# Reordering of the attention step on TensorE, ScalarE and VectorE: second-norm transposes, output projection, exponentials and router logits

A Trainium2 kernel in raw Bass, reviewed for correctness before it was run.

## The reference

~~~python
import numpy as np
import jax
import jax.numpy as jnp
def _softmax(x, axis=-1):
    return jax.nn.softmax(x, axis=axis)
def _gelu(x):
    return jax.nn.gelu(x, approximate=True)
def _silu(x):
    return jax.nn.silu(x)
def _sigmoid(x):
    return jax.nn.sigmoid(x)
def _layernorm(x, axis=-1, eps=1e-05):
    m = jnp.mean(x, axis=axis, keepdims=True)
    v = jnp.var(x, axis=axis, keepdims=True)
    return (x - m) / jnp.sqrt(v + eps)
def _scatter_add(tgt, idx, src, axis=0):
    return tgt.at[idx].add(src)
def _segment_sum(src, seg, n):
    return jax.ops.segment_sum(src, seg, n)
kernel_name = 'mk_flamingo_gated_d2_seqx_r4_644b22'
def setup_inputs(seed: int=0):
    np.random.seed(seed)
    _w = jnp.asarray
    def _rec_inputs():
        import jax
        import jax.numpy as jnp
        _rk = jax.random.key(seed)
        x = -0.0002928 + 1 * jax.random.normal(jax.random.fold_in(_rk, 1), (8, 256, 256), jnp.float32)
        _lenS = 256 - jax.random.randint(jax.random.fold_in(_rk, 7), (8,), 0, max(1, 256 // 4) + 1, jnp.int32)
        _lenS2 = 77 - jax.random.randint(jax.random.fold_in(_rk, 8), (8,), 0, max(1, 77 // 4) + 1, jnp.int32)
        _ctx_1024P = jax.random.normal(jax.random.fold_in(_rk, 11), (8, 16, 256), jnp.float32)
        _ctx_1024c = jax.random.dirichlet(jax.random.fold_in(_rk, 511), 0.3 * jnp.ones((16,), jnp.float32), (8, 77))
        _ctx_1024t = jnp.einsum('bsk,bkd->bsd', _ctx_1024c, _ctx_1024P)
        _ctx_1024t = _ctx_1024t * jax.lax.rsqrt(jnp.mean(jnp.square(_ctx_1024t)) + 1e-12) * 0.953939
        ctx_1024 = 4.13588e-05 + 0.999923 * (_ctx_1024t + 0.3 * jax.random.normal(jax.random.fold_in(_rk, 611), (8, 77, 256), jnp.float32))
        _g = jax.random.normal(jax.random.fold_in(_rk, 9001), (2, 2), jnp.float32)
        _g = jnp.sign(_g) * jnp.maximum(jnp.abs(_g), 1.0) + (_g == 0) * 1.0
        g_xattn = _g[0]
        g_ffn = _g[1]
        return (x, ctx_1024, g_xattn, g_ffn)
    x, ctx_1024, g_xattn, g_ffn = _rec_inputs()
    def _L0_xattn_setup():
        import jax, jax.numpy as jnp
        import numpy as np
        HIDDEN = 256
        NUM_HEADS = 16
        HEAD_DIM = HIDDEN // NUM_HEADS
        key = jax.random.key(seed)
        k1, k2, k3, k4, k5, k6 = jax.random.split(key, 6)
        B, SQ, SKV = (4, 256, 512)
        s = HIDDEN ** (-0.5)
        return {'xq': jax.random.normal(k1, (B, SQ, HIDDEN), jnp.float32), 'xkv': jax.random.normal(k2, (B, SKV, HIDDEN), jnp.float32), 'Wq': jax.random.normal(k3, (HIDDEN, HIDDEN), jnp.float32) * s, 'Wkv': jax.random.normal(k4, (2 * HIDDEN, HIDDEN), jnp.float32) * s, 'Wout': jax.random.normal(k5, (HIDDEN, HIDDEN), jnp.float32) * s, 'bout': jax.random.normal(k6, (HIDDEN,), jnp.float32) * 0.01}
    _L0_xattn_all = _L0_xattn_setup()
    _L0_xattn_in = {k: v for k, v in _L0_xattn_all.items() if k in ('Wq', 'Wkv', 'Wout', 'bout')}
    del _L0_xattn_all
    def _L0_ffn_setup():
        import jax, jax.numpy as jnp
        import numpy as np
        D_MODEL = 256
        D_FF = 704
        N_EXPERTS = 8
        key = jax.random.key(seed)
        k_in, k1, k2, k3 = jax.random.split(key, 4)
        scale = 0.02
        inputs = jax.random.normal(k_in, (4, N_EXPERTS * 512, D_MODEL), dtype=jnp.float32)
        w1 = jax.random.normal(k1, (N_EXPERTS, D_MODEL, D_FF), dtype=jnp.float32) * scale
        w3 = jax.random.normal(k3, (N_EXPERTS, D_MODEL, D_FF), dtype=jnp.float32) * scale
        w2 = jax.random.normal(k2, (N_EXPERTS, D_FF, D_MODEL), dtype=jnp.float32) * scale
        return {'inputs': inputs, 'w1': w1, 'w3': w3, 'w2': w2}
    _L0_ffn_all = _L0_ffn_setup()
    _L0_ffn_in = {k: v for k, v in _L0_ffn_all.items() if k in ('w1', 'w3', 'w2')}
    del _L0_ffn_all
    def _L1_xattn_setup():
        import jax, jax.numpy as jnp
        import numpy as np
        import math
        D_MODEL = 256
        NUM_HEADS = 16
        D_K = D_MODEL // NUM_HEADS
        def _split_heads(x):
            B, S, D = x.shape
            return x.reshape(B, S, NUM_HEADS, D_K).transpose(0, 2, 1, 3)
        key = jax.random.key(seed)
        ks = jax.random.split(key, 11)
        B, S, D = (2, 512, D_MODEL)
        scale = 1.0 / math.sqrt(D)
        inp = {'Q': jax.random.normal(ks[0], (B, S, D), jnp.float32), 'K': jax.random.normal(ks[1], (B, S, D), jnp.float32), 'V': jax.random.normal(ks[2], (B, S, D), jnp.float32), 'W_q': jax.random.normal(ks[3], (D, D), jnp.float32) * scale, 'b_q': jax.random.normal(ks[4], (D,), jnp.float32) * scale, 'W_k': jax.random.normal(ks[5], (D, D), jnp.float32) * scale, 'b_k': jax.random.normal(ks[6], (D,), jnp.float32) * scale, 'W_v': jax.random.normal(ks[7], (D, D), jnp.float32) * scale, 'b_v': jax.random.normal(ks[8], (D,), jnp.float32) * scale, 'W_o': jax.random.normal(ks[9], (D, D), jnp.float32) * scale, 'b_o': jax.random.normal(ks[10], (D,), jnp.float32) * scale}
        return inp
    _L1_xattn_all = _L1_xattn_setup()
    _L1_xattn_in = {k: v for k, v in _L1_xattn_all.items() if k in ('W_q', 'b_q', 'W_k', 'b_k', 'W_v', 'b_v', 'W_o', 'b_o')}
    del _L1_xattn_all
    def _L1_ffn_setup():
        import jax, jax.numpy as jnp
        import numpy as np
        import math
        D_MODEL = 256
        D_FF = 1024
        NUM_EXPERTS = 8
        NUM_SHARED = 1
        E_ROUTED = NUM_EXPERTS - NUM_SHARED
        TOP_K = 2
        CAP_FACTOR = 1.25
        B, S = (4, 512)
        T = B * S
        CAPACITY = math.ceil(CAP_FACTOR * T * TOP_K / E_ROUTED)
        SHARED_SCALE = 1.0
        def _layernorm(x, g, b, eps=1e-05):
            mu = jnp.mean(x, axis=-1, keepdims=True)
            var = jnp.mean((x - mu) ** 2, axis=-1, keepdims=True)
            return (x - mu) * jax.lax.rsqrt(var + eps) * g + b
        key = jax.random.key(seed)
        ks = jax.random.split(key, 10)
        s = 0.02
        return {'x': jax.random.normal(ks[0], (B, S, D_MODEL), dtype=jnp.float32), 'ln_g': jnp.ones((D_MODEL,), jnp.float32), 'ln_b': jnp.zeros((D_MODEL,), jnp.float32), 'Wr': jax.random.normal(ks[1], (D_MODEL, E_ROUTED), jnp.float32) * s, 'W1': jax.random.normal(ks[2], (E_ROUTED, D_MODEL, D_FF), jnp.float32) * s, 'W3': jax.random.normal(ks[3], (E_ROUTED, D_MODEL, D_FF), jnp.float32) * s, 'W2': jax.random.normal(ks[4], (E_ROUTED, D_FF, D_MODEL), jnp.float32) * s, 'W1s': jax.random.normal(ks[5], (D_MODEL, D_FF), jnp.float32) * s, 'W3s': jax.random.normal(ks[6], (D_MODEL, D_FF), jnp.float32) * s, 'W2s': jax.random.normal(ks[7], (D_FF, D_MODEL), jnp.float32) * s}
    _L1_ffn_all = _L1_ffn_setup()
    _L1_ffn_in = {k: v for k, v in _L1_ffn_all.items() if k in ('ln_g', 'ln_b', 'Wr', 'W1', 'W3', 'W2', 'W1s', 'W3s', 'W2s')}
    del _L1_ffn_all
    return {'x': x, 'ctx_1024': ctx_1024, 'g_xattn': g_xattn, 'g_ffn': g_ffn, 'L0_xattn_Wq': _L0_xattn_in['Wq'], 'L0_xattn_Wkv': _L0_xattn_in['Wkv'], 'L0_xattn_Wout': _L0_xattn_in['Wout'], 'L0_xattn_bout': _L0_xattn_in['bout'], 'L0_ffn_w1': _L0_ffn_in['w1'], 'L0_ffn_w3': _L0_ffn_in['w3'], 'L0_ffn_w2': _L0_ffn_in['w2'], 'L1_xattn_W_q': _L1_xattn_in['W_q'], 'L1_xattn_b_q': _L1_xattn_in['b_q'], 'L1_xattn_W_k': _L1_xattn_in['W_k'], 'L1_xattn_b_k': _L1_xattn_in['b_k'], 'L1_xattn_W_v': _L1_xattn_in['W_v'], 'L1_xattn_b_v': _L1_xattn_in['b_v'], 'L1_xattn_W_o': _L1_xattn_in['W_o'], 'L1_xattn_b_o': _L1_xattn_in['b_o'], 'L1_ffn_ln_g': _L1_ffn_in['ln_g'], 'L1_ffn_ln_b': _L1_ffn_in['ln_b'], 'L1_ffn_Wr': _L1_ffn_in['Wr'], 'L1_ffn_W1': _L1_ffn_in['W1'], 'L1_ffn_W3': _L1_ffn_in['W3'], 'L1_ffn_W2': _L1_ffn_in['W2'], 'L1_ffn_W1s': _L1_ffn_in['W1s'], 'L1_ffn_W3s': _L1_ffn_in['W3s'], 'L1_ffn_W2s': _L1_ffn_in['W2s']}
def reference(x, ctx_1024, g_xattn, g_ffn, L0_xattn_Wq, L0_xattn_Wkv, L0_xattn_Wout, L0_xattn_bout, L0_ffn_w1, L0_ffn_w3, L0_ffn_w2, L1_xattn_W_q, L1_xattn_b_q, L1_xattn_W_k, L1_xattn_b_k, L1_xattn_W_v, L1_xattn_b_v, L1_xattn_W_o, L1_xattn_b_o, L1_ffn_ln_g, L1_ffn_ln_b, L1_ffn_Wr, L1_ffn_W1, L1_ffn_W3, L1_ffn_W2, L1_ffn_W1s, L1_ffn_W3s, L1_ffn_W2s):
    import jax
    import jax.numpy as jnp
    def _L0_xattn_ref(xq, xkv, Wq, Wkv, Wout, bout):
        import jax, jax.numpy as jnp
        import numpy as np
        HIDDEN = 256
        NUM_HEADS = 16
        HEAD_DIM = HIDDEN // NUM_HEADS
        B, SQ, H = xq.shape
        SKV = xkv.shape[1]
        scale = HEAD_DIM ** (-0.5)
        q = (xq @ Wq.T).reshape(B, SQ, NUM_HEADS, HEAD_DIM)
        kv = (xkv @ Wkv.T).reshape(B, SKV, 2, NUM_HEADS, HEAD_DIM)
        k, v = (kv[:, :, 0], kv[:, :, 1])
        att = jax.nn.softmax(jnp.einsum('bxhd,byhd->bhxy', q, k) * scale, axis=-1)
        x = jnp.einsum('bhxy,byhd->bxhd', att, v).reshape(B, SQ, H)
        return x @ Wout.T + bout
    def _L0_ffn_ref(inputs, w1, w3, w2):
        import jax, jax.numpy as jnp
        import numpy as np
        D_MODEL = 256
        D_FF = 704
        N_EXPERTS = 8
        B, T, D = inputs.shape
        E = w1.shape[0]
        C = T // E
        x = inputs.reshape(B, E, C, D)
        gate = jnp.einsum('becd,edf->becf', x, w1)
        up = jnp.einsum('becd,edf->becf', x, w3)
        h = jax.nn.silu(gate) * up
        out = jnp.einsum('becf,efd->becd', h, w2)
        return out.reshape(B, T, D)
    def _L1_xattn_ref(Q, K, V, W_q, b_q, W_k, b_k, W_v, b_v, W_o, b_o):
        import jax, jax.numpy as jnp
        import numpy as np
        import math
        D_MODEL = 256
        NUM_HEADS = 16
        D_K = D_MODEL // NUM_HEADS
        def _split_heads(x):
            B, S, D = x.shape
            return x.reshape(B, S, NUM_HEADS, D_K).transpose(0, 2, 1, 3)
        q = _split_heads(Q @ W_q.T + b_q)
        k = _split_heads(K @ W_k.T + b_k)
        v = _split_heads(V @ W_v.T + b_v)
        scores = jnp.einsum('bhqd,bhkd->bhqk', q, k) / jnp.sqrt(jnp.float32(D_K))
        probs = jax.nn.softmax(scores, axis=-1)
        out = jnp.einsum('bhqk,bhkd->bhqd', probs, v)
        B, H, S, dk = out.shape
        out = out.transpose(0, 2, 1, 3).reshape(B, S, H * dk)
        return out @ W_o.T + b_o
    def _L1_ffn_ref(x, ln_g, ln_b, Wr, W1, W3, W2, W1s, W3s, W2s):
        import jax, jax.numpy as jnp
        import numpy as np
        import math
        D_MODEL = 256
        D_FF = 1024
        NUM_EXPERTS = 8
        NUM_SHARED = 1
        E_ROUTED = NUM_EXPERTS - NUM_SHARED
        TOP_K = 2
        CAP_FACTOR = 1.25
        B, S = (4, 512)
        T = B * S
        CAPACITY = math.ceil(CAP_FACTOR * T * TOP_K / E_ROUTED)
        SHARED_SCALE = 1.0
        def _layernorm(x, g, b, eps=1e-05):
            mu = jnp.mean(x, axis=-1, keepdims=True)
            var = jnp.mean((x - mu) ** 2, axis=-1, keepdims=True)
            return (x - mu) * jax.lax.rsqrt(var + eps) * g + b
        Bx, Sx, D = x.shape
        Tn = Bx * Sx
        h = _layernorm(x, ln_g, ln_b).reshape(Tn, D)
        logits = h @ Wr
        top_vals, top_idx = jax.lax.top_k(logits, TOP_K)
        gates = jax.nn.softmax(top_vals, axis=-1)
        idx = top_idx.T.reshape(-1)
        gat = gates.T.reshape(-1)
        tok = jnp.tile(jnp.arange(Tn), TOP_K)
        onehot = jax.nn.one_hot(idx, E_ROUTED, dtype=jnp.int32)
        pos = jnp.sum(jnp.cumsum(onehot, axis=0) * onehot, axis=-1) - 1
        keep = pos < CAPACITY
        pos_c = jnp.where(keep, pos, CAPACITY)
        xe = jnp.zeros((E_ROUTED, CAPACITY, D), h.dtype).at[idx, pos_c].set(h[tok], mode='drop')
        a = jnp.einsum('ecd,edf->ecf', xe, W1)
        b = jnp.einsum('ecd,edf->ecf', xe, W3)
        ye = jnp.einsum('ecf,efd->ecd', jax.nn.silu(a) * b, W2)
        out_slots = ye[jnp.clip(idx, 0, E_ROUTED - 1), jnp.clip(pos_c, 0, CAPACITY - 1)]
        out_slots = out_slots * (gat * keep.astype(gat.dtype))[:, None]
        routed = jnp.zeros((Tn, D), h.dtype).at[tok].add(out_slots)
        shared = jax.nn.silu(h @ W1s) * (h @ W3s) @ W2s
        out = routed + SHARED_SCALE * shared
        return out.reshape(Bx, Sx, D)
    x = x + jnp.tanh(g_xattn[0]) * _L0_xattn_ref(_layernorm(x, axis=-1), ctx_1024, L0_xattn_Wq, L0_xattn_Wkv, L0_xattn_Wout, L0_xattn_bout)
    x = x + jnp.tanh(g_ffn[0]) * _L0_ffn_ref(_layernorm(x, axis=-1), L0_ffn_w1, L0_ffn_w3, L0_ffn_w2)
    x = x + jnp.tanh(g_xattn[1]) * _L1_xattn_ref(_layernorm(x, axis=-1), ctx_1024, ctx_1024, L1_xattn_W_q, L1_xattn_b_q, L1_xattn_W_k, L1_xattn_b_k, L1_xattn_W_v, L1_xattn_b_v, L1_xattn_W_o, L1_xattn_b_o)
    x = x + jnp.tanh(g_ffn[1]) * _L1_ffn_ref(_layernorm(x, axis=-1), L1_ffn_ln_g, L1_ffn_ln_b, L1_ffn_Wr, L1_ffn_W1, L1_ffn_W3, L1_ffn_W2, L1_ffn_W1s, L1_ffn_W3s, L1_ffn_W2s)
    return x
_drawn_inputs = setup_inputs
def setup_inputs(seed=0):
    import zlib
    import numpy as np
    out = dict(_drawn_inputs(seed))
    spreads = {'g_ffn': (-1.0, 0.6), 'L1_ffn_ln_g': (1.0, 0.6), 'L1_ffn_ln_b': (0.0, 0.8)}
    factors = {'L0_xattn_bout': 8.0,
     'L0_ffn_w1': 3.151,
     'L0_ffn_w3': 3.123,
     'L0_ffn_w2': 3.11,
     'L1_xattn_b_q': 4.65,
     'L1_xattn_b_k': 8.0,
     'L1_ffn_Wr': 3.819,
     'L1_ffn_W1': 3.352,
     'L1_ffn_W3': 3.322,
     'L1_ffn_W2': 3.318}
    for name, (base, spread) in spreads.items():
        noise = np.random.default_rng([zlib.crc32(name.encode()), seed]).standard_normal(out[name].shape)
        drawn = base * np.exp(spread * noise) if base else spread * noise
        out[name] = jnp.asarray(drawn.astype(out[name].dtype))
    for name, factor in factors.items():
        out[name] = (out[name] * factor).astype(out[name].dtype)
    return out
~~~

## The kernel before

This version passed the check below.

Parts that the change does not touch are left out, as marked.

~~~python
from contextlib import ExitStack
import numpy as np
import concourse.bass as bass
from concourse import mybir
ALU = mybir.AluOpType
ACT = mybir.ActivationFunctionType
F32 = mybir.dt.float32
F32R = mybir.dt.float32r
I32 = mybir.dt.int32
AX_X = mybir.AxisListType.X
P = 128
B, S, D = 8, 256, 256
KT = D // P
HALVES = S // P
T = B * HALVES
KV, H, HD = 77, 16, 16
HT = H // KT
SC = KV * HT
PT = -(-SC // P)
KP = PT * P // HT
ROW_TILES = 4
HG = HT // ROW_TILES
KC = KV * HG
VW = P + HT
HALF_KEYS = B * KV // 2
WARM = 9
VT = -(-B * KV // P)
V_GROUPS = (((0,), (1, 2), (3, 4)), ((4,), (0, 1), (2, 3)))
# ... lines 29 to 32 left out
FT = F1 // P
SLOTS = E1 * CAP
ROW = D + 1
XE_ROWS = 6144
NOWHERE = 8192
TT, TR = 6, CAP // 6
TR_EVEN = TR // 16 * 16
HC = CAP // 2
EPS = 1e-5
PIECE = 512
Q, K, V, O = range(4)
def flamingo_program(nc, x, ctx_t, attn_w, rows, cols, gates, router_w, w_first, w_second, xe, ye, v_d, out):
    with ExitStack() as scope:
        def sem(name):
            return scope.enter_context(nc.semaphore(name))
        def psum(name, shape):
            return scope.enter_context(nc.psum_tensor(name, shape, F32))
# ... lines 50 to 55 left out
        xe = nc.dram_tensor("slot_rows", [XE_ROWS, ROW], F32, kind="Internal").ap()
# ... lines 57 to 181 left out
        stats2_done, mv2_done, eps2_done, rstd2_done, xn2_ready, xn2t_psum, stage_ready, hi_ready, lo_ready = (
            sem(n) for n in ("stats2_done", "mv2_done", "eps2_done", "rstd2_done", "xn2_ready", "xn2t_psum",
                             "stage_ready", "hi_ready", "lo_ready"))
        h_step = sem("h_step")
        logit_psum, logit_done = sem("logit_psum"), sem("logit_done")
        k_psum, kt_ready, kb_ready, q_psum, qt_ready = (sem(n) for n in ("k_psum", "kt_ready", "kb_ready", "q_psum", "qt_ready"))
        s_psum, max_done, sub_done, exp_done, recip_done = (
            sem(n) for n in ("s_psum", "max_done", "sub_done", "exp_done", "recip_done"))
        pt_psum, pt_ready, v_psum, v_ready, pv_psum, oq_ready, ot_psum, ot_ready, o_psum, x_new = (
            sem(n) for n in ("pt_psum", "pt_ready", "v_psum", "v_ready", "pv_psum", "oq_ready", "ot_psum", "ot_ready",
                             "o_psum", "x_new"))
        x_ffn, xb_done = sem("x_ffn"), sem("xb_done")
# ... lines 194 to 212 left out
        added, final, stored = sem("added"), sem("final"), sem("stored")
        def staged(layer, g):
            return g + 1 - layer
        HID_FREE = 2
# ... lines 217 to 219 left out
        SHARED_CHUNKS = B * S // PIECE
        EARLY = SHARED_CHUNKS - 1
        GU_SHARED = 0
        GU_ROUTED = GU_SHARED + FT * EARLY
        GU_LATE = GU_ROUTED + 2 * FT * E1
        STREAM = E1 + 2
        YR_FREE = 2
# ... lines 227 to 263 left out
        def _(sp):
# ... lines 265 to 272 left out
            def place_values(g, dt):
                v_g = v_d[bass.ds(g, 1), :, :].rearrange("a k n -> (a k) n")
                if not isinstance(g, int) or g > 0:
                    sp.wait_ge(pv_psum, KT * g - KT + 1 + dt)
                for h in range(HT):
# ... lines 278 to 280 left out
            def values_step(layer, b, n):
                g = b + B * layer
                early = layer == 0 and n is not None
                if early:
                    sp.wait_ge(v_out, values_stored(0, n + 1))
# ... lines 286 to 373 left out
            def load_slots(e):
                rows_e = xe[bass.ds(e * CAP, CAP), :] if not isinstance(e, int) else xe[e * CAP:(e + 1) * CAP, :]
                by_row = rows_e.rearrange("(j p) d -> p j d", p=TR)
                for r in (slice(0, TR_EVEN), slice(TR_EVEN, TR)):
# ... lines 378 to 413 left out
        def _(pe):
# ... lines 415 to 427 left out
            def norm_t(g):
# ... lines 429 to 431 left out
                transpose4(bank[0], xn).then_inc(xnt_psum, 1)
            def norm2_t(g):
                pe.wait_ge(xn2_ready, g + 1)
                transpose4(bank[0], xn2).then_inc(xn2t_psum, 1)
            def route_logits(g, o):
                pe.wait_ge(stage_ready, staged(1, g))
                for h in range(HALVES):
                    for kt in range(KT):
# ... lines 440 to 442 left out
            def scores(g, par, u, first):
                dt, qt = unit(g, u)
                if u == 2 or u == 0 and not first:
                    pe.wait_ge(sub_done, 4 * g + u)
                for hg in range(ROW_TILES):
# ... lines 448 to 451 left out
            def prob_transposes(g, u):
                pe.wait_ge(exp_done, 4 * g + u + 1)
                if not (isinstance(g, int) and g == 0 and u == 0):
                    pe.wait_ge(pt_ready, 8 * g + 2 * u)
                for grp, tiles in enumerate(((0, 1, 2), (3, 4))):
# ... lines 457 to 459 left out
            def weighted_values(g, dt):
                pe.wait_ge(pt_ready, 8 * g + 4 * dt + (6 if isinstance(g, int) and g == B and dt == 0 else 4))
                pe.wait_ge(v_in[dt], 16 * HT * (g + 1))
                for qt in range(HALVES):
                    for j in range(PT):
                        last = nc.tensor.matmul(bank[1][:, qt * VW:(qt + 1) * VW], prob_t[:, dt * PT + j, qt * P:(qt + 1) * P],
                                                v_blk[:, dt * PT + j, :], start=j == 0, stop=j == PT - 1)
                last.then_inc(pv_psum, 1)
            def out_transposes(g):
                pe.wait_ge(oq_ready, KT * g + KT)
                transpose4(bank[0], o_q).then_inc(ot_psum, 1)
            def project_out(g, o):
                pe.wait_ge(ot_ready, g + 1)
                for qt in range(HALVES):
                    for dt in range(KT):
                        last = nc.tensor.matmul(o[:, qt * D:(qt + 1) * D], o_t[:, dt, qt * P:(qt + 1) * P],
                                                wa[:, dt, O, :], start=dt == 0, stop=dt == KT - 1)
                last.then_inc(o_psum, 1)
            def queries(g):
                pe.wait_ge(xnt_ready, g + 1)
                for dt in range(KT):
                    for kt in range(KT):
                        last = nc.tensor.matmul(bank[0][:, dt * S:(dt + 1) * S], wa[:, kt, Q, dt * P:(dt + 1) * P],
                                                xn_t[:, kt, :], start=kt == 0, stop=kt == KT - 1)
                last.then_inc(q_psum, 1)
            def values(layer, i, o):
                for c, t in enumerate(V_GROUPS[layer][i]):
                    for kt in range(KT):
                        last = nc.tensor.matmul(o[0:v_tile_rows(t), c * D:(c + 1) * D], ctx_all[:, kt, t * P:t * P + v_tile_rows(t)],
                                                wa[:, kt, V, :], start=kt == 0, stop=kt == KT - 1)
                last.then_inc(v_psum, 1)
            def attention_step(layer, b, n, par):
                g = b + B * layer
                start = layer == 0 and n == 0
                some = n != 0
                two = n is None or n >= 2
                three = n is None or n >= 3
                final_step = n == B - 1
                pe.wait_ge(qt_ready, KT * g + KT)
                pe.wait_ge(kb_ready, g + 1)
                if not (layer == 1 and n == 0):
                    scores(g, par, 0, start)
                    scores(g, par, 1, start)
                if three:
                    norm2_t(g - 3)
                if some:
                    prob_transposes(g - 1, 2)
                if two:
                    if three:
                        pe.wait_ge(stage_ready, staged(layer, g - 3))
                    out_transposes(g - 2)
                if layer == 1 and three:
                    route_logits(g - 3, bank[1][:, HALVES * VW:])
                if some:
                    if layer == 0 and n == 1:
                        pe.wait_ge(v_ready, 3)
                    weighted_values(g - 1, 0)
                if some:
                    prob_transposes(g - 1, 3)
                if start:
                    pe.wait_ge(wv_in, 16)
                    values(0, 0, bank[1])
                if two:
                    pe.wait_ge(ot_ready, g - 1)
                if not final_step:
                    norm_t(g + 1)
                if start:
                    pe.wait_ge(v_ready, 1)
                    values(0, 1, bank[1])
                if n == 0:
                    queries(g + 1)
                if start:
                    pe.wait_ge(kt_ready, 1)
                if layer == 0 and n == 1:
                    pe.wait_ge(wa_in, 16)
                if some:
                    pe.wait_ge(oq_ready, KT * g - 1)
                if layer == 1 and three:
                    pe.wait_ge(logit_done, b - 2)
                if two:
                    project_out(g - 2, bank[1])
                scores(g, par, 2, start)
                scores(g, par, 3, start)
                if layer == 1 and n == 0:
                    pe.wait_ge(y0_done, 1)
                    pe.wait_ge(y0_late, 2)
                prob_transposes(g, 0)
                if some and not final_step:
                    queries(g + 1)
                if final_step:
                    pe.wait_ge(x_new, g - 1)
                    weighted_values(g - 1, 1)
                prob_transposes(g, 1)
                if start:
                    pe.wait_ge(v_ready, 2)
                    values(0, 2, bank[1])
                if some and not final_step:
                    if two:
                        pe.wait_ge(x_new, g - 1)
                    weighted_values(g - 1, 1)
                if final_step:
                    out_transposes(g - 1)
            def warm_array():
                pe.wait_ge(consts, 1)
                for _ in range(WARM):
                    nc.tensor.matmul(bank_p[0][:, 0:P], ones[:], ones[:], start=True, stop=True)
            def attention(layer):
                if layer == 0:
                    warm_array()
                    pe.wait_ge(wk_in, 16)
                    pe.wait_ge(ctx_all_in[0], 16)
                    keys(0, 0, key_bank(0, 0))
                    keys(1, 0, key_bank(1, 0)).then_inc(k_first, 1)
                    norm_t(0)
                    pe.wait_ge(wq_in, 16)
                    queries(0)
                    pe.wait_ge(ctx_all_in[1], 16)
                    keys(0, 1, bank_p[0][:, 0:HALF_KEYS])
                    keys(1, 1, bank_p[1][:, 0:HALF_KEYS]).then_inc(k_psum, 1)
                else:
                    pe.wait_ge(half_qt, KT)
                    pe.wait_ge(kb_ready, B + 1)
                    scores(B, 0, 0, False)
                    scores(B, 0, 1, False)
                    pe.wait_ge(xn_ready, B + 1)
                    half_norm_t(1).then_inc(xnt_psum, 1)
                    pe.wait_ge(xnt_ready, B + 1)
                    half_queries(1).then_inc(q_psum, 1)
                    pe.wait_ge(wa_in, 32)
                for n in range(3):
                    attention_step(layer, n, n, n % 2)
                with pe.Fori(0, 2) as pair:
                    attention_step(layer, 2 * pair + 3, None, 1)
# ... lines 593 to 595 left out
                prob_transposes(g, 2)
                pe.wait_ge(oq_ready, KT * g)
                weighted_values(g, 0)
                if layer == 1:
# ... lines 600 to 605 left out
                if layer == 0:
                    project_out(g - 1, banks[4])
                    pe.wait_ge(wv_in, 32)
                    values(1, 0, banks[5])
                pe.wait_ge(ot_ready, g)
                norm2_t(g - 2)
                pe.wait_ge(oq_ready, KT * g + 1)
                weighted_values(g, 1)
                if layer == 0:
                    pe.wait_ge(wk_in, 32)
                    keys(0, 0, key_bank(0, 0))
                    pe.wait_ge(stage_ready, staged(layer, g - 2))
                else:
                    route_logits(g - 2, bank[0])
                    project_out(g - 1, bank_p[0])
                    shared_gate_up(0, 1)
                    pe.wait_ge(logit_done, B - 2)
                out_transposes(g)
                if layer == 0:
                    keys(0, 1, key_bank(0, 1))
                project_out(g, bank[1])
                norm2_t(g - 1)
                if layer == 0:
                    values(1, 1, bank_p[0])
# ... lines 630 to 633 left out
                else:
                    shared_gate_up(0, 2)
                    route_logits(g - 1, bank[0])
                    shared_gate_up(0, 3)
                    pe.wait_ge(logit_done, B - 1)
                pe.wait_ge(stage_ready, staged(layer, g - 1))
                norm2_t(g)
                if layer == 0:
                    values(1, 2, bank_p[1])
                else:
                    route_logits(g, bank[0])
            def first_gate_up(e, m):
                pe.wait_ge(hi13, M0 * e + m + 1)
# ... lines 647 to 715 left out
            def down(o, at, width, n=None):
                for f in range(FT):
                    j, c = FT + f // 2, f % 2 * D
                    if n is not None:
                        pe.wait_ge(hid_ready, hid_count(n + f))
                    last = mm3(o, hid_hi[:, f, at:at + width], hid_lo[:, f, at:at + width], w_hi[:, j, c:c + D], w_lo[:, j, c:c + D],
                               f == 0, f == FT - 1)
                return last
            def shared_base(c):
                return FT * c + GU_SHARED if not isinstance(c, int) or c < EARLY else GU_LATE + FT * (c - EARLY)
            def shared_gate_up(c, f):
                n = shared_base(c) + f
                pe.wait_ge(gu_free, n + 2)
                gate_up(n, f, PIECE, *([a[:, kt, bass.ds(c * PIECE, PIECE)] for kt in range(KT)] for a in (act_hi, act_lo)))
            def shared_down(c, j):
                if not isinstance(c, int) or 4 * c + j >= 2:
                    pe.wait_ge(ys_done, 4 * c + j - 1)
                down(bank_p[j % 2][:, 0:D], j * P, P, shared_base(c) if j == 0 else None).then_inc(ys_psum, 1)
# ... lines 734 to 755 left out
            def slots_t(e, hf):
                pe.wait_ge(xe_load, 32 * (e + 1))
                for kt in range(KT):
                    n = 4 * e + KT * hf + kt
                    if not isinstance(e, int) or n >= KT:
                        pe.wait_ge(xe_ready, n - KT + 1)
                    for j in range(3):
# ... lines 763 to 799 left out
            TE = T * E1
# ... lines 801 to 829 left out
        def _(act):
# ... lines 831 to 852 left out
            def norm_t(g):
                act.wait_ge(xnt_psum, g + 1)
                nc.scalar.activation(xn_t[:].rearrange("p k s -> p (k s)"), bank[0][:], ACT.Copy).then_inc(xnt_ready, 1)
            def norm2_t(g, first):
                act.wait_ge(xn2t_psum, g + 1)
                if not first:
                    act.wait_ge(lo_ready, g)
                    act.wait_ge(hi_ready, g)
                nc.scalar.activation(stage[:].rearrange("p k s -> p (k s)"), bank[0][:], ACT.Copy).then_inc(stage_ready, 1)
            def high(layer, g, b):
                act.wait_ge(stage_ready, staged(layer, g))
                nc.scalar.activation(act_hi[:, :, bass.ds(b * S, S)], stage[:], ACT.Copy).then_inc(hi_ready, 1)
            def queries(layer, g):
                act.wait_ge(q_psum, g + 1)
                for dt in range(KT):
                    nc.scalar.activation(q_t[:, bass.ds(g % 2, 1), dt, :].rearrange("p a s -> p (a s)"),
                                         bank[0][:, dt * S:(dt + 1) * S], ACT.Identity,
                                         bias=bias_cols[:, layer, 0, dt:dt + 1]).then_inc(qt_ready, 1)
            def exps(g, u):
                act.wait_ge(sub_done, 4 * g + u + 1)
                pv = prob[u][:, 0:SC]
                nc.scalar.activation(pv, pv, ACT.Exp).then_inc(exp_done, 1)
            def probs_t(g, u):
                dt, qt = unit(g, u)
                for grp, (j, n) in enumerate(((0, 3), (3, 2))):
                    act.wait_ge(pt_psum, 8 * g + 2 * u + grp + 1)
                    at = dt * PT + j
                    nc.scalar.activation(prob_t[:, at:at + n, qt * P:(qt + 1) * P],
                                         bank_p[grp][:, 0:n * P].rearrange("p (j n) -> p j n", j=n), ACT.Copy).then_inc(pt_ready, 1)
            def out_t(layer, g):
                act.wait_ge(ot_psum, g + 1)
                for dt in range(KT):
                    last = nc.scalar.activation(o_t[:, dt, :], bank[0][:, dt * S:(dt + 1) * S], ACT.Identity,
                                                bias=bias_cols[:, layer, 2, dt:dt + 1])
                last.then_inc(ot_ready, 1)
            def values(layer, i, src):
                act.wait_ge(v_psum, len(V_GROUPS[0]) * layer + i + 1)
                for c, t in enumerate(V_GROUPS[layer][i]):
                    last = nc.scalar.activation(v_rows[0:v_tile_rows(t), t, :], src[0:v_tile_rows(t), c * D:(c + 1) * D], ACT.Copy)
                last.then_inc(v_ready, 1)
            def attention_step(layer, b, n):
                g = b + B * layer
                some = n != 0
                two = n is None or n >= 2
                three = n is None or n >= 3
                final_step = n == B - 1
                if three:
                    norm2_t(g - 3, layer == 0 and n == 3)
                    high(layer, g - 3, b - 3)
                if some:
                    probs_t(g - 1, 2)
                if two:
                    out_t(layer, g - 2)
                if some:
                    exps(g, 0)
                    probs_t(g - 1, 3)
                if layer == 0 and final_step:
                    first_loads(2)
                if layer == 0 and n == 0:
                    values(0, 0, bank[1])
                if not final_step:
                    norm_t(g + 1)
                if layer == 0 and n == 0:
                    values(0, 1, bank[1])
                if n == 0:
                    queries(layer, g + 1)
                    exps(g, 0)
                exps(g, 1)
                if layer == 1 and three:
                    keep_rows(b - 3, g - 3)
                probs_t(g, 0)
                if layer == 1 and n in (0, 1):
                    split13(M0 + n, piece13_slot_load(0, M0 + n), M0 + n)
                if layer == 0 and two:
                    p = bass.ds(b - 2, 1)
                    nc.scalar.activation(w_hi[:, p, :], raw[:, p, :], ACT.Copy).then_inc(hi13, 1)
                if layer == 1 and n is None:
                    nc.scalar.activation(w_hi[:, bass.ds(b + (FT - 3), 1), :], raw[:, bass.ds(b - 3, 1), :], ACT.Copy).then_inc(hi2, 1)
                if some and not final_step:
                    queries(layer, g + 1)
                probs_t(g, 1)
                exps(g, 2)
                if final_step:
                    out_t(layer, g - 1)
                exps(g, 3)
                if layer == 0 and n == 0:
                    values(0, 2, bank[1])
                if layer == 0 and n in (0, 1):
                    first_loads(n)
                if layer == 0 and (n is None or n == 2):
                    zero_slots(act, b - 2)
                if final_step:
                    warm_up(ACT.Silu)
            def first_loads(n):
                for m in range(3 * n, 3 * n + 3):
                    act.dma_start(raw[:, m, :], w_first[0, m]).then_inc(raw_in[m], 16)
                if n == 1:
                    matrix(act, 1, V).then_inc(wv_in, 16)
                if n == 2:
                    act.wait_ge(zeros, 1)
                    matrix(act, 1, K).then_inc(wk_in, 16)
# ... lines 954 to 963 left out
            def attention(layer):
# ... lines 965 to 995 left out
                if layer == 0:
                    values(1, 0, banks[5])
                norm2_t(g - 2, False)
                high(layer, g - 2, B - 3)
                if layer == 1:
                    keep_rows(B - 3, g - 2)
                    shared_silu(0, 1)
                out_t(layer, g)
                if layer == 1:
                    keep_rows(B - 2, g - 1)
                norm2_t(g - 1, False)
                high(layer, g - 1, B - 2)
                if layer == 0:
                    values(1, 1, bank_p[0])
# ... lines 1010 to 1013 left out
                else:
                    shared_silu(0, 2)
                    keep_rows(B - 1, g)
                    norm2_t(g, False)
                    high(layer, g, B - 1)
            def silu_of(n, buf, src, rows_n, width):
                act.wait_ge(gu_psum, n + 1)
# ... lines 1021 to 1032 left out
            def first_layer(e, par, before_it):
                for m in range(M0):
# ... lines 1035 to 1040 left out
                    if m == 1 and before_it:
                        act.wait_ge(y0_psum, e)
                        if not (isinstance(e, int) and e < 3):
                            act.wait_ge(y0_moved, 64 * (e - 2))
                        nc.scalar.activation(y0_rows[:, 1 - par, 0, :], bank_p[0][:, 0:D], ACT.Identity,
# ... lines 1046 to 1135 left out
        def _(dve):
            def carry(n):
                if not isinstance(n, int):
                    nc.vector.memset(waited[:], 0.0)
            def row_stats(src, st, st_sem, m, m_sem, g):
# ... lines 1141 to 1150 left out
            def norm_stats(layer, b, first):
# ... lines 1152 to 1156 left out
                if layer == 1:
                    dve.wait_ge(x_ffn, b + 1)
                if not first:
                    dve.wait_ge(xn_ready, g)
                carry(g)
# ... lines 1162 to 1167 left out
            def norm(layer, b, first):
                g = b + B * layer
                if not first:
                    dve.wait_ge(xnt_psum, g)
                normalise(lambda h: xs_row(b, h), xn, mv, rstd, rstd_done, xn_ready, g)
            def centre2(b, g):
                dve.wait_ge(xn2t_psum, g)
                if not (isinstance(b, int) and b == 0):
                    dve.wait_ge(rows_kept, b)
                dve.wait_ge(mv2_done, g + 1)
# ... lines 1178 to 1181 left out
            def norm2(layer, b, g, first):
                if layer == 0:
                    if not first:
                        dve.wait_ge(xn2t_psum, g)
                    normalise(lambda h: xs_row(b, h), xn2, mv2, rstd2, rstd2_done, xn2_ready, g)
# ... lines 1187 to 1193 left out
            def max_sub(g, u, start):
# ... lines 1195 to 1198 left out
                dve.wait_ge(max_done, 4 * g + u + 1)
                if not start:
                    dve.wait_ge(pt_psum, 8 * g - 8 + 2 * u + 2)
                nc.vector.tensor_tensor(by_tile(prob[u]), score_tiles(u).rearrange("p g (n h) -> p g n h", h=HG),
                                        of.unsqueeze(2).to_broadcast([P, ROW_TILES, KV, HG]), ALU.subtract).then_inc(sub_done, 1)
            def normalise_out(g, dt):
                dve.wait_ge(pv_psum, KT * g + dt + 1)
                pv = bank[1][:, 0:HALVES * VW].rearrange("p (q c) -> p q c", q=HALVES)
                nc.vector.reciprocal(recip[:], pv[:, :, P:]).then_inc(recip_done, 1)
                dve.wait_ge(recip_done, KT * g + dt + 1)
                nc.vector.tensor_tensor(o_q[:, :, dt * P:(dt + 1) * P].rearrange("p q (h d) -> p q h d", d=HD),
                                        pv[:, :, 0:P].rearrange("p q (h d) -> p q h d", d=HD),
                                        recip[:].unsqueeze(3).to_broadcast([P, HALVES, HT, HD]), ALU.mult).then_inc(oq_ready, 1)
            def add_attention(layer, b, g, o):
                dve.wait_ge(o_psum, g + 1)
                dve.wait_ge(xb_done, g + 1)
                two = xs[:, bass.ds(b * HALVES, HALVES), :].rearrange("p a d -> p (a d)")
                nc.vector.scalar_tensor_tensor(out=two, in0=o[:, 0:HALVES * D], scalar=tanh_gate[:, layer:layer + 1], in1=two,
                                               op0=ALU.mult, op1=ALU.add).then_inc(x_new, 1)
            def norm2_stats(b, g, first):
                dve.wait_ge(x_new, g + 1)
                if not first:
                    dve.wait_ge(xn2_ready, g)
                carry(g)
                row_stats(lambda h: xs_row(b, h), stats2, stats2_done, mv2, mv2_done, g)
            def keep_logits(b, src):
                dve.wait_ge(logit_psum, b + 1)
                nc.vector.tensor_copy(logits[:, bass.ds(b * HALVES, HALVES), :],
                                      src[:, 0:HALVES * 8].rearrange("p (h e) -> p h e", h=HALVES)).then_inc(logit_done, 1)
            def scale_rows():
                dve.wait_ge(tanh_done, 1)
                dve.wait_ge(rows_in, 32)
                for i in range(2):
                    last = nc.vector.tensor_scalar(row[:, i, :], row[:, i, :], tanh_gate[:, i:i + 1], None, ALU.mult)
                last.then_inc(bias_done, 1)
                nc.vector.tensor_scalar(row[:, 2, :], row[:, 2, :], (1.0 + EPS) ** -0.5, None, ALU.mult)
            def attention_step(layer, b, n):
                g = b + B * layer
                start = layer == 0 and n == 0
                some = n != 0
                two = n is None or n >= 2
                three = n is None or n >= 3
                final_step = n == B - 1
                ahead = n is None or n < B - 2
                if not (layer == 1 and n == 0):
                    max_sub(g, 0, start)
                    max_sub(g, 1, start)
                if some:
                    normalise_out(g - 1, 0)
                if layer == 1 and three:
                    keep_logits(b - 3, bank[1][:, HALVES * VW:])
                if start:
                    scale_rows()
                if ahead:
                    norm_stats(layer, b + 2, False)
                if two:
                    add_attention(layer, b - 2, g - 2, bank[1])
                    norm2_stats(b - 2, g - 2, layer == 0 and n == 2)
                max_sub(g, 2, start)
                if final_step:
                    normalise_out(g - 1, 1)
                max_sub(g, 3, start)
                if layer == 1 and two:
                    centre2(b - 2, g - 2)
                if two:
                    norm2(layer, b - 2, g - 2, layer == 0 and n == 2)
                if ahead:
                    norm(layer, b + 2, False)
                if some and not final_step:
                    normalise_out(g - 1, 1)
            def select_heads():
                dve.wait_ge(masked, 1)
                nc.vector.tensor_reduce(head_sel[:], ident[:].rearrange("p (n h) -> p h n", h=HT), AX_X, ALU.add).then_inc(sel_done, 1)
                dve.wait_ge(sel_done, 1)
            def clear_probs():
                for p in prob:
                    nc.vector.memset(p[:, SC:], 0.0)
            def clear_values():
                nc.vector.tensor_copy(v_blk[:, :, P:], head_sel[:].unsqueeze(1).to_broadcast([P, KT * PT, HT]))
                nc.vector.memset(v_blk[:, :, 0:P], 0.0).then_inc(v_zero, 1)
            def attention(layer):
                if layer == 0:
                    norm_stats(0, 0, True)
                    norm(0, 0, True)
                    norm_stats(0, 1, False)
                    select_heads()
                    clear_probs()
                    clear_values()
                    dve.wait_ge(v_zero, 1)
                    norm(0, 1, False)
                else:
                    clear_probs()
                    dve.wait_ge(y0_moved, 64 * (E0 - 1))
                    odd = xs[0:P - C0, 1:2 * HALVES:HALVES, :]
                    nc.vector.tensor_tensor(odd, odd, yh[0:P - C0, 1:2 * HALVES:HALVES, 0:D], ALU.add).then_inc(half_add, 1)
                    dve.wait_ge(y0_first, 1)
                    for b in range(2):
                        rows_b = xs[P - C0:P, HALVES * b + 1, :]
                        nc.vector.scalar_tensor_tensor(out=rows_b, in0=bank_p[0][b * C0:(b + 1) * C0, 0:D], scalar=tanh_gate[b * C0:(b + 1) * C0, 2:3],
                                                       in1=rows_b, op0=ALU.mult, op1=ALU.add).then_inc(x_ffn, 1)
                    dve.wait_ge(half_add, 2)
                    for b, (st, m) in enumerate(((stats, mv), (stats2, mv2))):
# ... lines 1301 to 1327 left out
                else:
                    normalise_out(g, 1)
                    keep_logits(B - 3, bank[0])
                    shared_hidden(0, 0)
                    add_attention(layer, B - 2, g - 1, bank_p[0])
# ... lines 1333 to 1340 left out
                if layer == 1:
                    keep_logits(B - 2, bank[0])
                    centre2(B - 1, g)
                norm2(layer, B - 1, g, False)
# ... lines 1345 to 1348 left out
                else:
                    for f in range(2, 4):
                        shared_hidden(0, f)
                    keep_logits(B - 1, bank[0])
            def product(n, buf, up, rows_n, width):
                dve.wait_ge(silu_done, n + 1)
# ... lines 1355 to 1384 left out
            def first_layer(e, par, before_it):
                for m in range(M0):
# ... lines 1387 to 1389 left out
                    if m == 1 and before_it:
                        dve.wait_ge(y0_psum, e)
                        if not (isinstance(e, int) and e < 3):
                            dve.wait_ge(y0_moved, 64 * (e - 2))
                        nc.vector.tensor_scalar(y0_rows[:, 1 - par, 1, :], bank_p[1][:, 0:D], tanh_gate[:, 2:3], None,
# ... lines 1395 to 1439 left out
            def shared_add(c, j):
                dve.wait_ge(ys_psum, 4 * c + j + 1)
                two = xs[:, 4 * c + j, :]
                src = last_banks[j] if c == EARLY else bank_p[j % 2]
                nc.vector.scalar_tensor_tensor(out=two, in0=src[:, 0:D], scalar=tanh_gate[:, 3:4], in1=two,
                                               op0=ALU.mult, op1=ALU.add).then_inc(ys_done, 1)
            def shared(c):
# ... lines 1447 to 1463 left out
            def expert(e):
# ... lines 1465 to 1478 left out
                for j in range(TT):
                    dve.wait_ge(yr_psum, TT * e + j + 1)
                    if j == 0 and not (isinstance(e, int) and e == 0):
                        dve.wait_ge(y_stored, 16 * TT * e)
                    nc.vector.tensor_copy(y_out[0:TR, j, :], bank_p[j % 2][0:TR, 0:D]).then_inc(yr_copied, 1)
            def routing_choices():
                steps = [0]
                def step(ins):
                    steps[0] += 1
                    ins.then_inc(choice, 1)
                    dve.wait_ge(choice, steps[0])
                dve.wait_ge(logit_done, B)
                lv = logits[:, :, 0:E1]
                wide = [P, T, E1]
# ... lines 1493 to 1590 left out
        def _(pool):
# ... lines 1592 to 1598 left out
            def add_out_bias(layer, b):
# ... lines 1600 to 1604 left out
                two = xs[:, bass.ds(b * HALVES, HALVES), :]
                nc.gpsimd.tensor_tensor(two, two, row[:, layer, :].unsqueeze(1).to_broadcast([P, HALVES, D]), ALU.add).then_inc(xb_done, 1)
            def add_first_layer(b):
                two = xs[:, bass.ds(b * HALVES, HALVES), :]
                nc.gpsimd.tensor_tensor(two, two, yh[:, bass.ds(b * HALVES, HALVES), 0:D], ALU.add).then_inc(x_ffn, 1)
            def keys_blocked(b, g):
                if not isinstance(g, int) or g >= 2:
# ... lines 1612 to 1802 left out
def kernel(**inputs):
# ... lines 1804 to 1847 left out
    ins = [nc.dram_tensor(k, v.shape, F32, kind="ExternalInput").ap() for k, v in arrays.items()]
    xe = nc.dram_tensor("slots_in", [SLOTS, D], F32, kind="Internal").ap()
    ye = nc.dram_tensor("slots_out", [SLOTS, D], F32, kind="Internal").ap()
    out = nc.dram_tensor("out_d", [P, T, D], F32, kind="ExternalOutput").ap()
    v_d = nc.dram_tensor("values", [2 * B, KP, D], F32, kind="Internal").ap()
# ... lines 1853 to 1856 left out
~~~

## The change

The change shortens the critical path of each attention step. The output transposes and weighted values go ahead of the second-norm transpose. The output projection moves up before the next batch's norm transpose, so that the residual add can start sooner. Router logits move to the end of the step, after the residual add has released `bank[1]`, which lets the projection drop its wait on `logit_done`. ScalarE and VectorE are reordered to match, with `exps(g, 1)` issued earlier and `keep_logits` placed beside the second `normalise_out`.

~~~diff
--- before.py
+++ after.py
@@ -499,29 +499,30 @@
                 pe.wait_ge(kb_ready, g + 1)
                 if not (layer == 1 and n == 0):
                     scores(g, par, 0, start)
                     scores(g, par, 1, start)
-                if three:
-                    norm2_t(g - 3)
                 if some:
                     prob_transposes(g - 1, 2)
                 if two:
-                    if three:
-                        pe.wait_ge(stage_ready, staged(layer, g - 3))
                     out_transposes(g - 2)
-                if layer == 1 and three:
-                    route_logits(g - 3, bank[1][:, HALVES * VW:])
                 if some:
                     if layer == 0 and n == 1:
                         pe.wait_ge(v_ready, 3)
                     weighted_values(g - 1, 0)
+                if two:
+                    pe.wait_ge(ot_ready, g - 1)
+                if three:
+                    norm2_t(g - 3)
                 if some:
                     prob_transposes(g - 1, 3)
                 if start:
                     pe.wait_ge(wv_in, 16)
                     values(0, 0, bank[1])
                 if two:
-                    pe.wait_ge(ot_ready, g - 1)
+                    pe.wait_ge(oq_ready, KT * g - 1)
+                    project_out(g - 2, bank[1])
+                if three:
+                    pe.wait_ge(stage_ready, staged(layer, g - 3))
                 if not final_step:
                     norm_t(g + 1)
                 if start:
                     pe.wait_ge(v_ready, 1)
@@ -533,12 +534,8 @@
                 if layer == 0 and n == 1:
                     pe.wait_ge(wa_in, 16)
                 if some:
                     pe.wait_ge(oq_ready, KT * g - 1)
-                if layer == 1 and three:
-                    pe.wait_ge(logit_done, b - 2)
-                if two:
-                    project_out(g - 2, bank[1])
                 scores(g, par, 2, start)
                 scores(g, par, 3, start)
                 if layer == 1 and n == 0:
                     pe.wait_ge(y0_done, 1)
@@ -547,16 +544,20 @@
                 if some and not final_step:
                     queries(g + 1)
                 if final_step:
                     pe.wait_ge(x_new, g - 1)
+                    if layer == 1:
+                        route_logits(g - 3, bank[1][:, HALVES * VW:])
                     weighted_values(g - 1, 1)
                 prob_transposes(g, 1)
                 if start:
                     pe.wait_ge(v_ready, 2)
                     values(0, 2, bank[1])
                 if some and not final_step:
                     if two:
                         pe.wait_ge(x_new, g - 1)
+                    if layer == 1 and three:
+                        route_logits(g - 3, bank[1][:, HALVES * VW:])
                     weighted_values(g - 1, 1)
                 if final_step:
                     out_transposes(g - 1)
             def warm_array():
@@ -895,30 +896,35 @@
                 some = n != 0
                 two = n is None or n >= 2
                 three = n is None or n >= 3
                 final_step = n == B - 1
-                if three:
-                    norm2_t(g - 3, layer == 0 and n == 3)
-                    high(layer, g - 3, b - 3)
                 if some:
                     probs_t(g - 1, 2)
                 if two:
                     out_t(layer, g - 2)
                 if some:
                     exps(g, 0)
+                if three:
+                    norm2_t(g - 3, layer == 0 and n == 3)
+                if some:
                     probs_t(g - 1, 3)
+                if three:
+                    high(layer, g - 3, b - 3)
                 if layer == 0 and final_step:
                     first_loads(2)
                 if layer == 0 and n == 0:
                     values(0, 0, bank[1])
+                if two:
+                    exps(g, 1)
                 if not final_step:
                     norm_t(g + 1)
                 if layer == 0 and n == 0:
                     values(0, 1, bank[1])
                 if n == 0:
                     queries(layer, g + 1)
                     exps(g, 0)
-                exps(g, 1)
+                if not two:
+                    exps(g, 1)
                 if layer == 1 and three:
                     keep_rows(b - 3, g - 3)
                 probs_t(g, 0)
                 if layer == 1 and n in (0, 1):
@@ -1244,10 +1250,8 @@
                     max_sub(g, 0, start)
                     max_sub(g, 1, start)
                 if some:
                     normalise_out(g - 1, 0)
-                if layer == 1 and three:
-                    keep_logits(b - 3, bank[1][:, HALVES * VW:])
                 if start:
                     scale_rows()
                 if ahead:
                     norm_stats(layer, b + 2, False)
@@ -1255,16 +1259,20 @@
                     add_attention(layer, b - 2, g - 2, bank[1])
                     norm2_stats(b - 2, g - 2, layer == 0 and n == 2)
                 max_sub(g, 2, start)
                 if final_step:
+                    if layer == 1:
+                        keep_logits(b - 3, bank[1][:, HALVES * VW:])
                     normalise_out(g - 1, 1)
                 max_sub(g, 3, start)
                 if layer == 1 and two:
                     centre2(b - 2, g - 2)
                 if two:
                     norm2(layer, b - 2, g - 2, layer == 0 and n == 2)
                 if ahead:
                     norm(layer, b + 2, False)
+                if layer == 1 and three and not final_step:
+                    keep_logits(b - 3, bank[1][:, HALVES * VW:])
                 if some and not final_step:
                     normalise_out(g - 1, 1)
             def select_heads():
                 dve.wait_ge(masked, 1)
~~~

## The check

The check is the build for the chip, then a run in the instruction-level simulator with its race detector on. The run must end, and the outputs must be finite and agree with the reference within bounds. The ways it can end:

A. it passes
B. a data race: two accesses to the same memory (SBUF, PSUM or DRAM) that nothing orders, a PSUM bank conflict among them
C. a semaphore race: a wait that different increments can meet, or an increment or clear that is not ordered with a wait and can change what the wait sees
D. deadlock or hang: instructions wait on each other for ever, whether the build finds the cycle, the simulator stops, or the run times out
E. NaN or inf turns up in an output or on the way
F. wrong values: finite, but they differ from the reference by more than the check allows
G. a read of memory that was never written or still holds another tile's data, or an access out of bounds
H. the build refuses the kernel: no space, an operand or instruction that the hardware rules do not allow, or a check of the builder such as low-precision accumulation
I. the chip stops the program with an error

## The review, before the run

**bank[1], the riskiest buffer.** One step g of layer 1 now uses it in this order:
- `weighted_values(g - 1, 0)` writes columns 0:272 (`HALVES * VW` = 2·136).
- `normalise_out(g - 1, 0)` reads them.
- `project_out(g - 2, bank[1])` writes all 512 columns.
- `add_attention` reads them.
- `route_logits(g - 3, bank[1][:, HALVES * VW:])` writes 272:288.
- `weighted_values(g - 1, 1)` writes 0:272.
- `keep_logits` reads 272:288, and `normalise_out(g - 1, 1)` reads 0:272.

Most of these links are closed:
- The projection follows `pe.wait_ge(oq_ready, KT * g - 1)`, so the first normalise has finished reading.
- Logits follow `pe.wait_ge(x_new, g - 1)`, so the residual add has finished.
- The next step's `weighted_values(g, 0)` follows `out_transposes(g - 1)`, which waits for `oq_ready` 2g. That is the second normalise, which comes after `keep_logits` on VectorE, so the dropped `logit_done` wait is covered against overwriting.

The last link is open. `keep_logits` waits only for `logit_psum`, which the logits matmul raises. TensorE's next work is `weighted_values(g - 1, 1)`. Its waits are `pt_ready` 8g (already met by `probs_t(g - 1, 3)`) and `v_in[1]`. Neither depends on `logit_done`.

VectorE runs `keep_logits` before `normalise_out(g - 1, 1)`, so the `pv_psum` wait that would order it behind the matmuls comes too late. TensorE may therefore be writing columns 0:272 of the bank while VectorE reads 272:288. The bytes are disjoint, but the bank and all four quadrants are the same. The Trainium skill's "PSUM — Partial Sum Buffer" page counts that as a collision even at disjoint columns.

The old order avoided it. The logits were written before `weighted_values(g - 1, 0)`, and `keep_logits` came after `normalise_out(g - 1, 0)` had waited for `pv_psum`. Nothing touched the bank again until `logit_done`.

The pair occurs in layer 1 for b = 3 to 7, the final step included. Overlap in time is plausible: the second weighted product is ten matmuls of 136 columns, while VectorE arrives after its score subtractions.

**bank[0].** Queries are followed by output transposes (`qt_ready`), `norm2_t` (`ot_ready`, g − 1), `norm_t` (`stage_ready`), then queries (`xnt_ready`). Each reuse has a wait. Safe.

**stage.** `route_logits(g - 3)` may still need it at the end of the step. ScalarE overwrites it only after the next step's `xn2t_psum`, which TensorE raises later in program order. `hi_ready` and `lo_ready` still guard the other readers. Safe.

**prob_t, o_q, o_t.** `prob_transposes(g, 0)` still follows `weighted_values(g - 1, 0)`. `o_q` is read by `out_transposes(g - 2)` before `pv_psum` lets it be overwritten. The projection waits on `ot_ready` g − 1. Safe.

**Counts.** Logits are made for b − 3 = 0 to 4 in steps 3 to 7, and for 5, 6 and 7 in the tail. `keep_logits` matches, so `logit_done` still reaches B. Exponentials stay in order 0, 1, 2, 3 for n = 0, n = 1 and later, so the `exp_done` thresholds hold.

**Deadlock.** TensorE's early projection needs `normalise_out(g - 1, 0)`, which needs scores 0 and 1 and the weighted product, all earlier. ScalarE's later `norm2_t` needs `exps(g, 0)` and TensorE work before it. `keep_logits` needs `x_new`, produced earlier on VectorE. `keep_rows` cannot wait for logits, since the tail calls `keep_rows(B - 2, g - 1)` before that batch's stage exists. No cycle found.

**Numerics and shapes.** The same instructions run on the same operands. The later `start` in `bank[1]` clears written-bits, not the stored logits.

Least trust: `keep_logits` against `weighted_values(g - 1, 1)` in `bank[1]`. The remaining doubt is whether the detector judges PSUM by bank or by byte.

A 0.30, B 0.60, C 0.01, D 0.04, E 0.01, F 0.02, G 0.01, H 0.01, I 0.00

Forecast: B

## The result

The version failed with a data race.

~~~text
PsumBankConflict: PSUM bank conflict (core 0): DVE READ(bank1) and the earlier PE WRITE(bank1) both use PSUM bank 1, partitions 0-31, and nothing orders them: the earlier instruction is PE instruction #1731 and engine DVE is only synchronized with PE instructions through #1721. Two engines may not access one 2048-byte PSUM bank within the same 32-partition quadrant at the same time, reads included and whether or not their bytes overlap (here partitions 0-127 on PE and 0-127 on DVE): the bank is one single-ported RAM per partition and the hardware does not arbitrate. On trn2 the NEFF runs to completion and NRT reports TRAINIUM_NC_ERROR_TYPE_PSUM_COLLISION (NRT_EXEC_COMPLETED_WITH_ERR, code 1004), a colliding read can return corrupted data and a colliding Activation or DVE write is mostly dropped; measured for every pairing of a PE write, an Activation read or write and a DVE read or write in one block, clean across quadrants and across banks. Order the two with a semaphore wait, or put them on different banks. (neuron-cc's scheduler fences such pairs, in a pass concourse does not run; Tile serializes the accesses to each PSUM bank.)
Prior Instruction I-2679 :  PE Matmult out=[dt.float32@bank1_set+136:[[512, 128], [1, 136]]] in=[dt.float32@v_blk_78_set+1224:[[1360, 128], [1, 136]], dt.float32@prob_t_82_set+2432:[[2560, 128], [1, 128]]] start_tensor_calc=False stop_tensor_calc=True tile_size=(128, 128) tile_position=(0, 0)  update:S[pv_psum]++1
Current Instruction I-6561 : DVE TensorCopy out=[dt.float32@logits_96_set:R[DVE_tmp_6570][[128, 128], [1, 16]]] in=[dt.float32@bank1_set+272:[[512, 128], [1, 16]]]  update:S[logit_done]++1
~~~

## The repair

A later version passed the same check. Against the failing version:

~~~diff
--- before.py
+++ after.py
@@ -1255,28 +1255,30 @@
                     scale_rows()
                 if ahead:
                     norm_stats(layer, b + 2, False)
                 if two:
                     add_attention(layer, b - 2, g - 2, bank[1])
                     norm2_stats(b - 2, g - 2, layer == 0 and n == 2)
                 max_sub(g, 2, start)
                 if final_step:
                     if layer == 1:
+                        dve.wait_ge(pv_psum, KT * g)
                         keep_logits(b - 3, bank[1][:, HALVES * VW:])
                     normalise_out(g - 1, 1)
                 max_sub(g, 3, start)
                 if layer == 1 and two:
                     centre2(b - 2, g - 2)
                 if two:
                     norm2(layer, b - 2, g - 2, layer == 0 and n == 2)
                 if ahead:
                     norm(layer, b + 2, False)
                 if layer == 1 and three and not final_step:
+                    dve.wait_ge(pv_psum, KT * g)
                     keep_logits(b - 3, bank[1][:, HALVES * VW:])
                 if some and not final_step:
                     normalise_out(g - 1, 1)
             def select_heads():
                 dve.wait_ge(masked, 1)
                 nc.vector.tensor_reduce(head_sel[:], ident[:].rearrange("p (n h) -> p h n", h=HT), AX_X, ALU.add).then_inc(sel_done, 1)
                 dve.wait_ge(sel_done, 1)
             def clear_probs():
                 for p in prob:
~~~

## Which parts matter

Each of these was run through the same check:

- only the part of the repair at lines 1264 to 1264 (from `keep_logits(b - 3, bank[1][:, HALVES * VW:])`) of the failing version: failed with a data race, as before
- only the part of the repair at lines 1274 to 1274 (from `keep_logits(b - 3, bank[1][:, HALVES * VW:])`) of the failing version: failed with a data race, as before

## Why

The fault is a PSUM bank conflict on `bank[1]` in layer 1. VectorE reads the router logits there while TensorE may still be writing the second weighted product of the previous batch.

After the change TensorE ends a step with two consecutive users of that bank. `route_logits(g - 3, bank[1][:, HALVES * VW:])` writes the logits, and `weighted_values(g - 1, 1)` writes columns 0:272 straight after. The second waits only on `pt_ready` and `v_in`, so nothing from VectorE's logit copy holds it back.

VectorE runs `keep_logits(b - 3, ...)` and then `normalise_out(g - 1, 1)`. `keep_logits` waits for `logit_psum` alone, which orders it behind the logits but not behind the product. The wait that covers the product, `dve.wait_ge(pv_psum, KT * g + dt + 1)`, is inside the call that comes after it.

The message identifies the pair. The read starts at column 272 and takes 16 columns, as in `src[:, 0:HALVES * 8]`. The write is at column 136 = `VW`, so `qt` is 1. Its `prob_t` offset 2432 is 9·256 + 128, and its `v_blk` offset 1224 is 9·136. Tile 9 is `dt * PT + j` with `dt` = 1 and `j` = 4. It is therefore the last matmul of `weighted_values(..., 1)`, the one that raises `pv_psum`.

VectorE is synchronized through #1721 and the writer is #1731. The distance of ten equals `HALVES * PT` = 2·5 matmuls. That fits #1721 being the last logits matmul if waits are not numbered. The bytes are disjoint, but bank and quadrants are the same.

The earlier version was ordered. The logits came before `weighted_values(g - 1, 0)`, and `keep_logits` came after `normalise_out(g - 1, 0)` had waited for that product. `project_out` then waited for `logit_done` before TensorE used the bank again.

The repair puts `dve.wait_ge(pv_psum, KT * g)` before both calls. Each batch raises `pv_psum` twice, so the second product of batch g − 1 brings it to 2(g − 1) + 2 = 2g. The read now starts after all ten matmuls.

TensorE's next writer of the bank, `weighted_values(g, 0)`, follows `out_transposes(g - 1)` in code order. That call waits for `oq_ready` = 2g, which `normalise_out(g - 1, 1)` raises after `keep_logits`, so the read is fenced on both sides. This is a cure: the wait orders the two accesses. It is also the same value that `normalise_out(g - 1, 1)` waits for next.

The wait closes no cycle. `weighted_values(g - 1, 1)` needs `x_new` from `add_attention`, which stands earlier on VectorE than `keep_logits`.

Both added lines are needed. One guards the final step and the other the earlier steps, so each trip executes at most one of them. Each line alone failed with a data race as before, so both call sites were unordered. The printed report writes `logits` at a register-held offset, which fits the call in the loop rather than the unrolled final step. Which trip it was is not settled.

The moved `exps(g, 1)`, `norm2_t` and early `project_out` did not have to move back. They are unchanged in the passing version.

Moving `keep_logits` behind `normalise_out(g - 1, 1)` instead would leave the next step's `weighted_values(g, 0)` unfenced, since `oq_ready` would rise before the read (not run).

## On a chip

Yes, if the two accesses overlap in time. The Trainium skill's "PSUM — Partial Sum Buffer" page reports that a TensorE write against a VectorE read in one bank and quadrant raises `PSUM_COLLISION` even at disjoint columns, and that colliding reads mostly return wrong data, here router logits. No chip run is shown, so whether the overlap would occur in practice rests on nothing shown.

## The review in hindsight

The review forecast B and named the exact pair. The deciding step was listing every user of `bank[1]` in order and asking of each neighbouring pair what orders it. That led to "`keep_logits` waits only for `logit_psum`" and to the observation that VectorE's `pv_psum` wait "comes too late".

It also checked the other direction, from `keep_logits` to the next step's `weighted_values(g, 0)` through `oq_ready`, and called it covered. The repair relies on that chain and passes. It placed the conflict in the final step as well as the earlier ones, which the two partial runs bear out. Its one stated doubt, bank or byte, is settled by the message: the detector judges by bank and quadrant, "whether or not their bytes overlap".

## What to carry to other kernels

When producers and consumers that share a PSUM bank are reordered, list all users of the bank in the new order and, for each pair on different engines, neighbours or not, find what orders the two, in both directions. Disjoint columns do not help: bank and quadrant are what must be ordered. A wait inside the next call does not protect a read placed before that call. Where one access is issued from several branches, check and fence every branch, since fixing one left the other failing here.
